# A change to a kernel

A Trainium2 kernel in raw Bass. Each change is traced through the code before it is run; then its result is given, and at the end why.

## The inputs

From the reference program:

~~~python
kernel_name = 'mk_rec_standalone_d1_rec_r8_585824'
_drawn_inputs = setup_inputs
def setup_inputs(seed: int=0):
    np.random.seed(seed)
    _w = jnp.asarray
    def _rec_inputs():
        import jax
        import jax.numpy as jnp
        _rk = jax.random.key(seed)
        r_x = -0.000154596 + 0.999967 * jax.random.normal(jax.random.fold_in(_rk, 1), (2048, 64, 128), jnp.float32)
        return r_x
    r_x = _rec_inputs()
    def _L0_rec_setup():
        import jax, jax.numpy as jnp
        import numpy as np
        B, F, E = (2048, 64, 128)
        ATT_D, HEADS = (32, 4)
        def _split_heads(t):
            b, f, _ = t.shape
            return t.reshape(b, f, HEADS, ATT_D).transpose(2, 0, 1, 3)
        key = jax.random.key(seed)
        k0, k1, k2, k3, k4 = jax.random.split(key, 5)
        return {'x': jax.random.normal(k0, (B, F, E), dtype=jnp.float32), 'W_query': jax.random.normal(k1, (E, ATT_D * HEADS), dtype=jnp.float32) * 0.05, 'W_key': jax.random.normal(k2, (E, ATT_D * HEADS), dtype=jnp.float32) * 0.05, 'W_value': jax.random.normal(k3, (E, ATT_D * HEADS), dtype=jnp.float32) * 0.05, 'W_res': jax.random.normal(k4, (E, ATT_D * HEADS), dtype=jnp.float32) * 0.05}
    _L0_rec_all = _L0_rec_setup()
    _L0_rec_in = {k: v for k, v in _L0_rec_all.items() if k in ('W_query', 'W_key', 'W_value', 'W_res')}
    del _L0_rec_all
    return {'r_x': r_x, 'L0_rec_W_query': _L0_rec_in['W_query'], 'L0_rec_W_key': _L0_rec_in['W_key'], 'L0_rec_W_value': _L0_rec_in['W_value'], 'L0_rec_W_res': _L0_rec_in['W_res']}
def setup_inputs(seed=0):
    import zlib
    import numpy as np
    out = dict(_drawn_inputs(seed))
    spreads = {}
    factors = {}
    for name, (base, spread) in spreads.items():
        noise = np.random.default_rng([zlib.crc32(name.encode()), seed]).standard_normal(out[name].shape)
        drawn = base * np.exp(spread * noise) if base else spread * noise
        out[name] = jnp.asarray(drawn.astype(out[name].dtype))
    for name, factor in factors.items():
        out[name] = (out[name] * factor).astype(out[name].dtype)
    return out
~~~

## The kernel

This version passes the check below.

~~~python
from contextlib import ExitStack
import concourse.bass as bass
from concourse import mybir
F32 = mybir.dt.float32
F32R = mybir.dt.float32r
ALU = mybir.AluOpType
ACT = mybir.ActivationFunctionType
AX_X = mybir.AxisListType.X
P = 128
HEADS = 4
D = 32
F = 64
BLK = 32
PAIRS = 2
SEQS = 2
TILES = 4
HALF = 2
BANK = 512
TOK = TILES * P
HTOK = HALF * P
VW = D + 1
O_AT = TILES * F
RING = 4
def attention_program(nc, x, w_query, w_key, w_value, w_res, out):
    B, _, E = x.shape
    COLS = HEADS * D
    assert E == P and COLS == P and x.shape[1] == F and F * SEQS == P
    N = B // (SEQS * TILES)
    assert N * SEQS * TILES == B and N % RING == 0 and N > 2 * RING
    x_blocks = x.rearrange("(n u s) (g t) (b i) -> n b t (u s g) i", u=TILES, s=SEQS, t=BLK, i=BLK)
    out_bodies = out.rearrange("(n u s) f e -> n (s f) u e", u=TILES, s=SEQS)
    with ExitStack() as ctx:
        def sb(name, shape, dt=F32):
            return ctx.enter_context(nc.sbuf_tensor(name, shape, dt))
        def banks(name, n=1):
            return ctx.enter_context(nc.psum_tensor(name, [P, n * BANK], F32))
        def sem(name):
            return ctx.enter_context(nc.semaphore(name))
        ident = sb("ident", [P, P])
        w_raw = sb("w_raw", [P, 4, COLS])
        w_hi = sb("w_hi", [P, 4, COLS], F32R)
        w_lo = sb("w_lo", [P, 4, COLS], F32R)
        x_in = sb("x_in", [P, 2, TOK])
        x_t = sb("x_t", [P, TOK])
        x_hi = [sb(f"x_hi{n}", [P, TOK], F32R) for n in range(RING)]
        x_lo = [sb(f"x_lo{n}", [P, TOK], F32R) for n in range(RING)]
        y = sb("y", [P, 2, TILES, COLS])
        qk = sb("qk", [P, 2, 2, HTOK])
        vr = [sb(f"vr{n}", [P, 2, 4, HALF, PAIRS, VW]) for n in range(RING)]
        v_diag = [sb(f"v_diag{n}", [P, SEQS, 2, HALF, PAIRS, 2, VW]) for n in range(2)]
        row_max = sb("row_max", [P, HEADS * TILES])
        shifted = sb("shifted", [P, TILES, HEADS, F])
        probs = sb("probs", [P, TILES, HEADS, F])
        probs_t = sb("probs_t", [P, 2, HALF * PAIRS, P])
        inv_sum = sb("inv_sum", [P, TILES, HEADS])
        attn = sb("attn", [P, 2, TILES, HEADS, D])
        ps_so = banks("ps_so", HEADS)
        ps_qk, ps_vr, ps_pt = banks("ps_qk"), banks("ps_vr"), banks("ps_pt")
        w_loaded = sem("w_loaded")
        x_loaded = [sem(f"x_loaded{n}") for n in range(2)]
        y_stored = [sem(f"y_stored{n}") for n in range(2)]
        ident_zero, ident_ready = sem("ident_zero"), sem("ident_ready")
        ones_ready, diag_zero = sem("ones_ready"), sem("diag_zero")
        whi_ready, wlo_ready = sem("whi_ready"), sem("wlo_ready")
        xt_done, xhi_ready, xlo_ready = sem("xt_done"), sem("xhi_ready"), sem("xlo_ready")
        s_done, max_ready, shifted_ready, probs_ready = sem("s_done"), sem("max_ready"), sem("shifted_ready"), sem("probs_ready")
        v_moved = sem("v_moved")
        o_done, inv_ready, attn_ready, y_ready = sem("o_done"), sem("inv_ready"), sem("attn_ready"), sem("y_ready")
        qk_done, qk_ready = sem("qk_done"), sem("qk_ready")
        vr_done, vr_ready = sem("vr_done"), sem("vr_ready")
        pt_done, pt_ready, sum_ready = sem("pt_done"), sem("pt_ready"), sem("sum_ready")
        block = ctx.enter_context(nc.Block())
        def run(step):
            for i in range(N + 3):
                step(i, i % RING)
        def run_looped(engine, step):
            for i in range(RING):
                step(i, i)
            with engine.Fori(1, N // RING - 1) as ring:
                for n in range(RING):
                    step(ring * RING + n, n)
            for i in range(N - RING, N + 2):
                step(i, i % RING)
        def has(i):
            return not isinstance(i, int) or 0 <= i < N
        def halves(i, a):
            return i * 2 + a + 1
        def dma_count(i, n, each):
            return (i - n % 2) * (8 * each) + 16 * each
        @block.sync
        def _(sp):
            def load(i, n):
                for b in range(E // BLK):
                    sp.dma_start(x_in[b * BLK:(b + 1) * BLK, n % 2].rearrange("t (c i) -> t c i", i=BLK),
                                 x_blocks[i, b]).then_inc(x_loaded[n % 2], 16)
            def step(i, n):
                if has(i + 4):
                    sp.wait_ge(xt_done, i + 3)
                    load(i + 4, n)
                if has(i - 3):
                    sp.wait_ge(y_ready, i - 2)
                    sp.dma_start(out_bodies[i - 3], y[:, (n + 1) % 2]).then_inc(y_stored[(n + 1) % 2], 16)
            for i in range(4):
                if i >= 2:
                    sp.wait_ge(xt_done, i - 1)
                load(i, i)
            run(step)
            for n in range(2):
                sp.wait_ge(y_stored[n], 8 * N)
        @block.gpsimd
        def _(pool):
            def step(i, n):
                if has(i - 2):
                    pool.wait_ge(attn_ready, i - 1)
                    if has(i - 4):
                        pool.wait_ge(y_stored[n % 2], dma_count(i - 4, n, 1))
                    for a in range(2):
                        nc.gpsimd.tensor_tensor(
                            y[:, n % 2, a * HALF:(a + 1) * HALF].rearrange("k t (p j d) -> k j (t p) d", j=2, d=D),
                            attn[:, n % 2, a * HALF:(a + 1) * HALF].rearrange("k t (p j) d -> k j (t p) d", j=2),
                            vr[(n + 2) % RING][:, a, 2:4, :, :, 0:D].rearrange("k j t p d -> k j (t p) d"),
                            ALU.add).then_inc(sum_ready, 1)
                if has(i):
                    pool.wait_ge(vr_ready, halves(i, 1))
                    if has(i - 2):
                        pool.wait_ge(o_done, i - 1)
                    if has(i - 2):
                        pool.wait_ge(sum_ready, halves(i - 2, 1))
                    for j in range(2):
                        for m, seq in enumerate((1 - j, j)):
                            nc.gpsimd.tensor_copy(
                                v_diag[n % 2][j * F:(j + 1) * F, seq, :, :, :, j].rearrange("k a t p d -> k a (t p) d"),
                                vr[n][seq * F:(seq + 1) * F, :, j].rearrange("k a t p d -> k a (t p) d"),
                            ).then_inc(v_moved, 1)
                            if m == 0 or j == 1:
                                pool.wait_ge(v_moved, i * 4 + j * 2 + m + 1)
            nc.gpsimd.memset(ident[:, :], 0.0).then_inc(ident_zero, 1)
            for n in range(RING):
                last = nc.gpsimd.memset(vr[n][:, :, :, :, :, :], 1.0)
            last.then_inc(ones_ready, 1)
            for n in range(2):
                last = nc.gpsimd.memset(v_diag[n][:, :, :, :, :, :, :], 0.0)
            last.then_inc(diag_zero, 1)
            pool.wait_ge(diag_zero, 1)
            pool.wait_ge(ident_zero, 1)
            nc.gpsimd.affine_select(out=ident[:, :], in_=ident[:, :], compare_op=ALU.not_equal, fill=1.0, base=0,
                                    pattern=[[-1, P]], channel_multiplier=1).then_inc(ident_ready, 1)
            run(step)
        @block.tensor
        def _(pe):
            def project_qk(i, n, a):
                pe.wait_ge(xlo_ready, i + 1)
                if a == 1 or has(i - 1):
                    pe.wait_ge(qk_ready, halves(i, a) - 1)
                tok = slice(a * HTOK, (a + 1) * HTOK)
                for w in range(2):
                    ps = ps_qk[:, w * HTOK:(w + 1) * HTOK]
                    nc.tensor.matmul(ps, w_hi[:, w, :], x_hi[n][:, tok], start=True, stop=False)
                    nc.tensor.matmul(ps, w_lo[:, w, :], x_hi[n][:, tok], start=False, stop=False)
                    last = nc.tensor.matmul(ps, w_hi[:, w, :], x_lo[n][:, tok], start=False, stop=True)
                last.then_inc(qk_done, 1)
            def project_vr(i, n, a):
                if a == 1 or has(i - 1):
                    pe.wait_ge(vr_ready, halves(i, a) - 1)
                w_vr_hi = w_hi[:, 2:4, :].rearrange("p w c -> p (w c)")
                w_vr_lo = w_lo[:, 2:4, :].rearrange("p w c -> p (w c)")
                for t in range(HALF):
                    ps = ps_vr[:, t * 2 * COLS:(t + 1) * 2 * COLS]
                    tok = slice((a * HALF + t) * P, (a * HALF + t + 1) * P)
                    nc.tensor.matmul(ps, x_hi[n][:, tok], w_vr_hi, start=True, stop=False)
                    nc.tensor.matmul(ps, x_hi[n][:, tok], w_vr_lo, start=False, stop=False)
                    last = nc.tensor.matmul(ps, x_lo[n][:, tok], w_vr_hi, start=False, stop=True)
                last.then_inc(vr_done, 1)
            def score(i, a):
                for u in range(a * HALF, (a + 1) * HALF):
                    for s in range(SEQS):
                        for h in range(HEADS):
                            b = u % HALF * SEQS + s
                            rows, at = slice(h * D, (h + 1) * D), h * BANK + u * F
                            last = nc.tensor.matmul(
                                ps_so[s * F:(s + 1) * F, at:at + F], qk[rows, a, 0, b * F:(b + 1) * F],
                                qk[rows, a, 1, b * F:(b + 1) * F], start=True, stop=True)
                return last
            def transpose_probs(i, a):
                if a == 1 or has(i - 1):
                    pe.wait_ge(pt_ready, halves(i, a) - 1)
                for t in range(HALF):
                    for p in range(PAIRS):
                        c, pair = t * PAIRS + p, probs[:, a * HALF + t, p * 2:p * 2 + 2, :].rearrange("q j f -> q (j f)")
                        last = nc.tensor.transpose(ps_pt[:, c * P:(c + 1) * P], pair, ident[:, :])
                last.then_inc(pt_done, 1)
            def weigh_values(i, n):
                for a in range(2):
                    for t in range(HALF):
                        for p in range(PAIRS):
                            for s in range(SEQS):
                                at = (a * HALF + t) * BANK + O_AT + p * 2 * VW
                                last = nc.tensor.matmul(
                                    ps_so[s * F:(s + 1) * F, at:at + 2 * VW],
                                    probs_t[:, a, t * PAIRS + p, s * F:(s + 1) * F],
                                    v_diag[n % 2][:, s, a, t, p].rearrange("k j d -> k (j d)"), start=True, stop=True)
                last.then_inc(o_done, 1)
            def step(i, n):
                if has(i):
                    if has(i - 1):
                        pe.wait_ge(shifted_ready, i)
                    if has(i - 3):
                        pe.wait_ge(attn_ready, i - 2)
                    pe.wait_ge(qk_ready, halves(i, 0))
                    score(i, 0)
                if has(i - 2):
                    pe.wait_ge(pt_ready, halves(i - 2, 1))
                    pe.wait_ge(v_moved, (i - 2) * 4 + 4)
                    if not has(i):
                        pe.wait_ge(shifted_ready, N)
                        pe.wait_ge(attn_ready, i - 2)
                    weigh_values(i - 2, n)
                if has(i):
                    pe.wait_ge(qk_ready, halves(i, 1))
                    score(i, 1).then_inc(s_done, 1)
                if has(i - 1):
                    pe.wait_ge(probs_ready, i)
                    transpose_probs(i - 1, 0)
                if has(i + 1):
                    project_qk(i + 1, (n + 1) % RING, 0)
                if has(i):
                    project_vr(i, n, 0)
                if has(i - 1):
                    transpose_probs(i - 1, 1)
                if has(i + 1):
                    project_qk(i + 1, (n + 1) % RING, 1)
                if has(i):
                    project_vr(i, n, 1)
            pe.wait_ge(ident_ready, 1)
            pe.wait_ge(wlo_ready, 1)
            project_qk(0, 0, 0)
            project_qk(0, 0, 1)
            run_looped(pe, step)
        @block.scalar
        def _(act):
            def copy_qk(i, a):
                act.wait_ge(qk_done, halves(i, a))
                if has(i - 1):
                    act.wait_ge(s_done, i)
                nc.scalar.copy(qk[:, a].rearrange("p w t -> p (w t)"), ps_qk[:, :]).then_inc(qk_ready, 1)
            def copy_vr(i, n, a):
                act.wait_ge(vr_done, halves(i, a))
                if has(i - 4):
                    act.wait_ge(v_moved, (i - 4) * 4 + 4)
                    act.wait_ge(sum_ready, halves(i - 4, a))
                nc.scalar.copy(
                    vr[n][:, a, :, :, :, 0:D],
                    ps_vr[:, :].rearrange("k (t j p d) -> k j t p d", t=HALF, j=4, p=PAIRS)).then_inc(vr_ready, 1)
            def clip(i, n):
                act.wait_ge(sum_ready, halves(i, 1))
                nc.scalar.activation(y[:, n].rearrange("k t c -> k (t c)"), y[:, n].rearrange("k t c -> k (t c)"),
                                     ACT.Relu).then_inc(y_ready, 1)
            def copy_pt(i, a):
                act.wait_ge(pt_done, halves(i, a))
                if has(i - 1):
                    act.wait_ge(o_done, i)
                nc.scalar.copy(probs_t[:, a].rearrange("p c q -> p (c q)"), ps_pt[:, :]).then_inc(pt_ready, 1)
            def step(i, n):
                if has(i - 3):
                    clip(i - 3, (n + 1) % 2)
                if has(i - 1):
                    copy_pt(i - 1, 0)
                if has(i + 1):
                    copy_qk(i + 1, 0)
                if has(i):
                    copy_vr(i, n, 0)
                if has(i - 1):
                    copy_pt(i - 1, 1)
                if has(i + 1):
                    copy_qk(i + 1, 1)
                if has(i):
                    act.wait_ge(shifted_ready, i + 1)
                    if has(i - 1):
                        act.wait_ge(pt_done, halves(i - 1, 1))
                    nc.scalar.activation(probs[:, :].rearrange("q u h f -> q (u h f)"),
                                         shifted[:, :].rearrange("q u h f -> q (u h f)"),
                                         ACT.Exp).then_inc(probs_ready, 1)
                    copy_vr(i, n, 1)
            for w, weight in enumerate((w_query, w_key)):
                act.dma_start(w_raw[:, w, :], weight).then_inc(w_loaded, 16)
            for w, weight in ((2, w_value), (3, w_res)):
                for j in range(2):
                    act.dma_start(w_raw[:, w, j * F:(j + 1) * F].rearrange("e (p d) -> e p d", p=PAIRS),
                                  weight.rearrange("e (p j d) -> e j p d", p=PAIRS, j=2)[:, j]).then_inc(w_loaded, 16)
            act.wait_ge(w_loaded, 96)
            nc.scalar.copy(w_hi[:, :, :], w_raw[:, :, :]).then_inc(whi_ready, 1)
            act.wait_ge(ones_ready, 1)
            copy_qk(0, 0)
            copy_qk(0, 1)
            run(step)
        @block.vector
        def _(dve):
            def split_x(i, n):
                dve.wait_ge(x_loaded[n % 2], dma_count(i, n, 4))
                if has(i - 1):
                    dve.wait_ge(xlo_ready, i)
                nc.vector.transpose(x_t[:, :], x_in[:, n % 2]).then_inc(xt_done, 1)
                dve.wait_ge(xt_done, i + 1)
                if has(i - 4):
                    dve.wait_ge(vr_done, halves(i - 4, 1))
                nc.vector.tensor_copy(x_hi[n][:, :], x_t[:, :]).then_inc(xhi_ready, 1)
                dve.wait_ge(xhi_ready, i + 1)
                nc.vector.tensor_tensor(x_lo[n][:, :], x_t[:, :], x_hi[n][:, :].bitcast(F32),
                                        ALU.subtract).then_inc(xlo_ready, 1)
            def step(i, n):
                bank = ps_so[:, :].rearrange("q (h c) -> q h c", h=HEADS)
                scores = bank[:, :, 0:O_AT].rearrange("q h (u f) -> q h u f", f=F)
                heads = bank[:, :, O_AT:O_AT + HEADS * VW].rearrange("q u (h d) -> q u h d", d=VW)
                if has(i):
                    dve.wait_ge(s_done, i + 1)
                    nc.vector.reduce_max(row_max[:, :].rearrange("q (h u) -> q h u", h=HEADS), scores,
                                         AX_X).then_inc(max_ready, 1)
                    dve.wait_ge(max_ready, i + 1)
                    if has(i - 1):
                        dve.wait_ge(probs_ready, i)
                    nc.vector.tensor_tensor(shifted[:, :].rearrange("q u h f -> q h u f"), scores,
                                            row_max[:, :].rearrange("q (h u) -> q h u", h=HEADS).unsqueeze(3)
                                            .to_broadcast([P, HEADS, TILES, F]),
                                            ALU.subtract).then_inc(shifted_ready, 1)
                if has(i - 2):
                    dve.wait_ge(o_done, i - 1)
                    nc.vector.reciprocal(inv_sum[:, :, :], heads[:, :, :, D]).then_inc(inv_ready, 1)
                    dve.wait_ge(inv_ready, i - 1)
                    if has(i - 4):
                        dve.wait_ge(sum_ready, halves(i - 4, 1))
                    nc.vector.tensor_tensor(
                        attn[:, n % 2], heads[:, :, :, 0:D],
                        inv_sum[:, :, :].unsqueeze(3).to_broadcast([P, TILES, HEADS, D]),
                        ALU.mult).then_inc(attn_ready, 1)
                if has(i + 2):
                    split_x(i + 2, (n + 2) % RING)
            dve.wait_ge(whi_ready, 1)
            nc.vector.tensor_tensor(w_lo[:, :, :], w_raw[:, :, :], w_hi[:, :, :].bitcast(F32),
                                    ALU.subtract).then_inc(wlo_ready, 1)
            split_x(0, 0)
            split_x(1, 1)
            run(step)
_INS = ["r_x", "L0_rec_W_query", "L0_rec_W_key", "L0_rec_W_value", "L0_rec_W_res"]
def kernel(**inputs):
    import numpy as _np
    import concourse.bacc as _bacc
    from concourse import mybir as _mybir
    from concourse.bass_utils import run_bass_kernel_spmd as _run
    nc = _bacc.Bacc("TRN2", target_bir_lowering=False, num_devices=1)
    arrays, args = {}, []
    for name in _INS:
        a = _np.ascontiguousarray(inputs[name])
        arrays[f"in_{name}_dram"] = a
        args.append(nc.dram_tensor(f"in_{name}_dram", a.shape, _mybir.dt.from_np(a.dtype), kind="ExternalInput").ap())
    shape = inputs["r_x"].shape
    out = nc.dram_tensor("out_0_dram", shape, _mybir.dt.float32, kind="ExternalOutput").ap()
    attention_program(nc, *args, out)
    r = _run(nc, [arrays], core_ids=[0])
    return r.results[0]["out_0_dram"]
~~~

## The check

Each version is built for the chip and then run in the instruction-level simulator with its race detector on. The run must end, and the outputs must be finite and agree with the reference within bounds. A version can fail by a data race, a semaphore race, a deadlock, NaN or inf, wrong values, a read of memory that it has not written, or a refusal by the build. The simulator fills memory that was never written with NaN and refuses most reads of bytes that still belong to an earlier tile.

## Change 1, to the kernel above

~~~diff
--- before.py
+++ after.py
@@ -201,22 +201,17 @@
                                     v_diag[n % 2][:, s, a, t, p].rearrange("k j d -> k (j d)"), start=True, stop=True)
                 last.then_inc(o_done, 1)
             def step(i, n):
-                if has(i):
-                    if has(i - 1):
-                        pe.wait_ge(shifted_ready, i)
-                    if has(i - 3):
-                        pe.wait_ge(attn_ready, i - 2)
-                    pe.wait_ge(qk_ready, halves(i, 0))
+                if has(i - 1):
+                    pe.wait_ge(shifted_ready, i if has(i) else N)
+                if has(i - 3):
+                    pe.wait_ge(attn_ready, i - 2)
+                if has(i - 2):
+                    pe.wait_ge(v_moved, (i - 2) * 4 + 4)
+                    pe.wait_ge(pt_ready, halves(i - 2, 1))
+                    weigh_values(i - 2, n)
+                if has(i):
+                    pe.wait_ge(qk_ready, halves(i, 1))
                     score(i, 0)
-                if has(i - 2):
-                    pe.wait_ge(pt_ready, halves(i - 2, 1))
-                    pe.wait_ge(v_moved, (i - 2) * 4 + 4)
-                    if not has(i):
-                        pe.wait_ge(shifted_ready, N)
-                        pe.wait_ge(attn_ready, i - 2)
-                    weigh_values(i - 2, n)
-                if has(i):
-                    pe.wait_ge(qk_ready, halves(i, 1))
                     score(i, 1).then_inc(s_done, 1)
                 if has(i - 1):
                     pe.wait_ge(probs_ready, i)
~~~

### Trace

1. The diff has one hunk, in the PE `step`.
 - The `shifted_ready` wait moves from under `has(i)` to `has(i - 1)`, with value `i if has(i) else N`.
 - The `attn_ready` wait moves from under `has(i)` to `has(i - 3)`.
 - `weigh_values(i - 2, n)` moves ahead of `score(i, 0)`, and its `v_moved` and `pt_ready` waits swap order. It touches all four `ps_so` banks, `probs_t`, `v_diag` and `o_done`.
 - The wait `qk_ready >= halves(i, 0)` disappears, and `halves(i, 1)` now precedes both score halves. This touches `qk` and `s_done`.

2. First trips of the waits.
 - i=0: `has(-1)`, `has(-3)` and `has(-2)` are false. The wait is `qk_ready >= 2`, then both halves are scored and `s_done` becomes 1.
 - The ACT prelude runs `copy_qk(0, 0)` and `copy_qk(0, 1)`, fed by the two `project_qk` calls of the PE prelude. The second of those waits for `qk_ready >= 1`, which the first copy gives. So 2 is reached.
 - i=1: `shifted_ready >= 1`, then `qk_ready >= 4`. i=2: `shifted_ready >= 2`, `v_moved >= 4`, `pt_ready >= 2`, `weigh_values(0)`, then `qk_ready >= 6`.
 - i=3 adds `attn_ready >= 1`. These are the old thresholds, apart from the stronger `qk_ready`.

3. Does the stronger `qk_ready` wait close a cycle? PE step i now needs 2i+2 before its first score matmul.
 - The increment is `copy_qk(i, 1)` in ACT step i-1. It waits for `qk_done >= 2i+2`, from `project_qk(i, ..., 1)` in PE step i-1, and `s_done >= i`, also from PE step i-1.
 - In front of it ACT runs `clip(i-4)`, `copy_pt(i-2, 0)`, `copy_qk(i, 0)`, `copy_vr(i-1, ..., 0)` and `copy_pt(i-2, 1)`.
 - `copy_pt(i-2, ...)` needs `o_done >= i-2`, which `weigh_values(i-3)` gives in PE step i-1. `copy_vr(i-1, ..., 0)` needs `vr_done` 2i-1 from PE step i-1, `v_moved` 4(i-5)+4 and an old `sum_ready`.
 - `clip(i-4)` needs `sum_ready` 2(i-4)+2 from pool step i-2, which rests on `attn_ready >= i-3` from DVE step i-2.
 - None of these needs anything that PE step i issues. The chain closes at PE step i-1.

4. Does the earlier `weigh_values` wait on something that needed `score(i, 0)`?
 - Its `pt_ready >= 2(i-2)+2` comes from `copy_pt(i-2, 1)` in ACT step i-1, traced above.
 - Its `v_moved >= 4(i-2)+4` comes from pool step i-2. That step needs `attn_ready >= i-3`, the `y_stored` count of i-6, `vr_ready >= 2(i-2)+2`, `o_done >= i-3` and `sum_ready` of i-4.
 - `vr_ready` for i-2 ends with ACT step i-2, whose Exp needs `shifted_ready >= i-1`, hence `s_done >= i-1`. No `s_done` of step i appears. Moreover `s_done` was never incremented between `score(i, 0)` and the old `weigh_values`, so no other engine could have seen the half score. This rules out a deadlock from the reordering.

5. PSUM: could weigh write a bank while DVE reads it? `weigh_values` writes columns from `O_AT` = 256, width 66 at offsets 0 and 66, up to 388, in banks `a * HALF + t` = 0 to 3. Scores fill columns 0 to 255 of the same banks, so the bank matters rather than the column.
 - DVE step i-1 reads scores through `shifted_ready` = i. It then reads heads of i-3 through reciprocal and multiply, up to `attn_ready` = i-2.
 - Both waits now stand ahead of `weigh_values`: `pe.wait_ge(shifted_ready, ...)` and `pe.wait_ge(attn_ready, i - 2)`.
 - At i=2 there is no `attn_ready` wait, but DVE step 1 has no heads read, since `has(-1)` is false. Only the `shifted_ready >= 2` wait is needed.
 - In the other direction, the next DVE read waits for `s_done >= i+1`. That increment sits on the last matmul of `score(i, 1)`, after every `ps_so` write of the step. The Trainium skill's TensorE page states that matmuls complete in program order, so the weigh writes are finished too.

6. Written bits. Each score and each weigh matmul is its own group with `start=True, stop=True`. The PSUM page of the Trainium skill says that the first-matmul flag clears bits over the bank and written quadrants, not data. A weigh result followed by a score in the same bank therefore keeps its data. No matmul here accumulates onto another, so the new order gives the same values.

7. Row tiles. The skill's PSUM page warns of two row tiles writing one bank at once.
 - Score head h uses rows 32h to 32h+31 and writes only bank h. The new adjacency of `score(i, 0)` to `score(i, 1)` is head 3 in bank 3 followed by head 0 in bank 0, so each bank keeps one row tile.
 - Weigh uses all 128 rows. Its last matmul writes bank 3, and the next one is score head 0 in bank 0. Full-row matmuls occupy every row group, and the score-to-weigh boundary merely turns round: the first score into bank 3 comes three matmuls later, where a weigh-to-score boundary existed before `score(i, 1)` as well.

8. Operands in SBUF.
 - `qk` half 0 is read under `qk_ready >= 2i+2`, which implies 2i+1 as ACT alone increments it in order. Its overwrite, `copy_qk(i+1, 0)`, waits for `s_done >= i+1`, after both halves.
 - `probs_t` is overwritten by `copy_pt(i-1, ...)` under `o_done >= i-1`, which the last weigh matmul of PE step i gives.
 - `v_diag[n % 2]` is overwritten in pool step i under the same `o_done >= i-1`. All hold with weigh moved earlier.

9. Semaphore values: can a wait be met by other increments? `pt_ready`, `qk_ready`, `shifted_ready` and `attn_ready` each have one incrementing engine and grow monotonically. `v_moved` comes from the pool alone, whose own waits cover its first, third and fourth copies; the third wait, at 4i+3, also covers the second. The target 4(i-2)+4 is the full count.

10. Middle and tail trips.
 - The loop starts at i=4 with a register value. `has` is true for any non-int, so `i if has(i) else N` picks i and every guard is taken. The last loop value is N-5.
 - i=N: `has(N-1)` holds, so `shifted_ready >= N`, then `attn_ready >= N-2` from DVE step N-1, and `weigh_values(N-2)`.
 - i=N+1: `has(N)` is false, so the `shifted_ready` wait is absent, but PE already passed it at step N and no later score read exists. `attn_ready >= N-1` comes from DVE step N, which needs `o_done >= N-1` from PE step N. Then `weigh_values(N-1)` runs. All terms arrive.

11. Weighing: the riskiest new access is the `weigh_values` write into all `ps_so` banks at the start of the step, with the scores of the previous trip only just read. It is closed by `pe.wait_ge(shifted_ready, i if has(i) else N)` together with `pe.wait_ge(attn_ready, i - 2)`. The stronger `qk_ready` wait costs overlap only. No fault was found, so the forecast is a pass.

Verdict before the run: it passes the check (chance of passing: 95 in 100).

### Result

The version passed the check.

## Why change 1 passed

A near version failed with a data race:

~~~text
PsumBankConflict: PSUM bank conflict (core 0): DVE READ(ps_so) and the earlier PE WRITE(ps_so) both use PSUM bank 0, partitions 0-31, and nothing orders them: the earlier instruction is PE instruction #167 and engine DVE is only synchronized with PE instructions through #164.
Prior Instruction I-5629 :  PE Matmult out=[dt.float32@ps_so_set+322:[[2048, 64], [1, 66]]] in=[dt.float32@v_diag0_set+66:[[1056, 128], [1, 66]], dt.float32@probs_t_set+128:[[1024, 128], [1, 64]]] start_tensor_calc=True stop_tensor_calc=True tile_size=(128, 64) tile_position=(0, 0) 
[cut]
~~~

From that version to this one:

~~~diff
--- before.py
+++ after.py
@@ -202,19 +202,16 @@
                 last.then_inc(o_done, 1)
             def step(i, n):
-                if has(i):
-                    if has(i - 1):
-                        pe.wait_ge(shifted_ready, i)
-                    if has(i - 3):
-                        pe.wait_ge(attn_ready, i - 2)
+                if has(i - 1):
+                    pe.wait_ge(shifted_ready, i if has(i) else N)
+                if has(i - 3):
+                    pe.wait_ge(attn_ready, i - 2)
+                if has(i - 2):
+                    pe.wait_ge(v_moved, (i - 2) * 4 + 4)
+                    pe.wait_ge(pt_ready, halves(i - 2, 1))
+                    weigh_values(i - 2, n)
+                if has(i):
                     pe.wait_ge(qk_ready, halves(i, 1))
                     score(i, 0)
                     score(i, 1).then_inc(s_done, 1)
-                if has(i - 2):
-                    pe.wait_ge(pt_ready, halves(i - 2, 1))
-                    pe.wait_ge(v_moved, (i - 2) * 4 + 4)
-                    if not has(i):
-                        pe.wait_ge(shifted_ready, N)
-                        pe.wait_ge(attn_ready, i - 2)
-                    weigh_values(i - 2, n)
                 if has(i - 1):
                     pe.wait_ge(probs_ready, i)
~~~

The change could most easily have broken at the banks that scores and weighted values share. `ps_so` holds scores in columns 0 to 255 and heads from `O_AT` = 256 in the same four banks. PE writes both kinds, and DVE starts reading on `s_done`.

The version puts `weigh_values(i - 2, n)` before `score(i, 1).then_inc(s_done, 1)`. While scores remain, DVE's `s_done` wait therefore covers the weigh writes too. `shifted_ready` and `attn_ready >= i - 2`, ahead of weigh as they were before the change, cover the previous DVE reads.

The near version issued both scores with `s_done` first and weighed afterwards. Its message shows a prior PE write at `ps_so_set+322`, with `v_diag0_set+66` and `probs_t_set+128`. That is 256 + 66, so a = 0, t = 0, p = 1, s = 0: the third weigh matmul, in bank 0. DVE was synchronized only through #164, and #167 is three later, so #164 is likely the last score matmul, which carries `s_done`. The DVE read is likely `reduce_max` or the subtraction.

The deciding rule is that engines must be ordered per bank and quadrant, even at disjoint columns. The skill's PSUM page states it, and the message names only the bank and partitions 0-31, without the columns of the DVE read.

On a chip. No chip run of this version is shown, and a pass in the simulator leaves that open.

The trace in hindsight. The forecast was right. Step 5 decided it, with both directions of the bank hazard. It overreaches in "the next DVE read waits for `s_done >= i+1`": at i = N and N+1 there is no score, and the heads read is gated by `o_done >= i-1`, on the last weigh matmul, so the conclusion stands. Step 9 miscounts in "the third wait, at 4i+3": the pool waits at 4i+1, 4i+3 and 4i+4, so 4i+3 is the second wait. The thresholds and producers in steps 2, 3, 4, 8 and 10 recount correctly. The pass settles the deadlock doubts of steps 3 and 4 for the simulator; the row-tile argument of step 7 rests on the code and the PSUM page, not on the pass.

To carry over. When matmul groups that share PSUM banks are reordered, check that the increment releasing the reading engine sits after every PE write to those banks in the trip, whatever the columns, or that PE waits for that read before any later write to them. Check too that the waits for the previous reads stand ahead of the first write.
